# A change to a kernel

A Trainium2 kernel in raw Bass. Each change is traced through the code before it is run; then its result is given, and at the end why.

## The inputs

The reference program's inputs, by name, type and shape:

~~~text
L0_attn_x: float32 [4, 2048, 512]
L0_attn_W_in: float32 [2048, 512]
L0_attn_conv_w: float32 [1024, 1, 4]
L0_attn_conv_b: float32 [1024]
L0_attn_W_B: float32 [64, 1024]
L0_attn_W_C: float32 [1024, 64]
L0_attn_D_param: float32 [1024]
L0_attn_W_out: float32 [512, 1024]
L0_attn_ln_gamma: float32 [512]
L0_attn_ln_beta: float32 [512]
L0_ffn_gate_w: float32 [8, 512]
L0_ffn_ln_gamma: float32 [512]
L0_ffn_ln_beta: float32 [512]
L0_ffn_fc1s: float32 [8, 2048, 512]
L0_ffn_b1s: float32 [8, 2048]
L0_ffn_fc2s: float32 [8, 512, 2048]
L0_ffn_b2s: float32 [8, 512]
~~~

## The kernel

This version passes the check below. Parts that the changes do not touch are left out, as marked.

~~~python
from contextlib import ExitStack
import concourse.bass as bass
from concourse import mybir
from concourse.alu_op_type import AluOpType as ALU
F32 = mybir.dt.float32
F32R = mybir.dt.float32r
BF16 = mybir.dt.bfloat16
U32 = mybir.dt.uint32
ACT = mybir.ActivationFunctionType
AX = mybir.AxisListType
RADD = bass.bass_isa.ReduceOp.add
P = 128
N, D, C, S, E, F = 8192, 512, 1024, 64, 8, 2048
SEQ = 2048
TB = 512
NB = N // TB
BPS = SEQ // TB
J = TB // P
NT = N // P
KD = D // P
NC_ = C // P
NW = 2 * NC_
FT = F // P
CAP = N // E
XW = D + E
EPS = 1e-5
DECAY, INPUT_FACTOR = 0.95, 0.05
LO = 32
HI = CAP // LO
GATE_GAP = 808
EXPERT_GAP = 240
class Counts:
    def __init__(self, nc, stack):
        self.nc, self.stack, self.counts = nc, stack, []
    def count(self, name, start=1):
        c = self.stack.enter_context(self.nc.semaphore(name))
        self.counts.append((c, start))
        return c
    def tick(self, name):
        return self.stack.enter_context(self.nc.semaphore(name))
    def start(self, sp):
        for c, start in self.counts:
            sp.sem_inc(c, start)
class Mem:
    def __init__(self, nc, stack, counts):
        self.nc, self.stack, self.counts = nc, stack, counts
        self.count, self.tick = counts.count, counts.tick
        self.ends_at = {}
    def sb(self, name, shape, dt=F32):
        tile = self.stack.enter_context(self.nc.sbuf_tensor(name, shape, dt))
        self.ends_at[name] = self.nc.sbuf_base
        return tile
    def over(self, name, end, size, shape, dt=F32):
        return self.nc.alloc_sbuf_tensor_at(name, shape, dt, offset=end - size)
def f(ap):
    return ap.bitcast(F32)
class RowEnds:
# ... lines 58 to 92 left out
    def load_x(self, sp, b, j, first_turn=False):
        if not first_turn:
            sp.wait_ge(self.c_fin, (b - 1) * J + j + 1 + 1)
        sp.dma_start(self.x_rows[j][:, :], self.x[b, j]).then_inc(self.c_xt[j], 16)
    def store(self, sp, b, j):
        sp.wait_ge(self.c_fin, b * J + j + 1 + 1)
        sp.dma_start(self.out[b, j], self.res[j][:, :]).then_inc(self.c_st[j], 16)
# ... lines 100 to 118 left out
    def add_beta(self, pool, b, j):
        pool.wait_ge(self.c_s, b * J + j + 1 + 1)
        pool.tensor_tensor(self.x_rows[j][:, :], self.x_rows[j][:, :], self.beta[:, :],
                           ALU.add).then_inc(self.c_sb, 1)
# ... lines 123 to 138 left out
        dve.wait_ge(self.c_po, n + 1 + 1)
        dve.wait_ge(self.c_mv, b * J + 1)
        dve.bn_stats(self.stats[:, j, :], self.res[j][:, :]).then_inc(self.c_bn, 1)
        dve.wait_ge(self.c_bn, n + 1 + 1)
        dve.wait_ge(self.c_rs, b + 1)
        dve.wait_ge(self.c_fin, b * J + 1)
        dve.sem_inc(self.d_tick, 1)
        dve.bn_aggr(self.mv[:, j, :], self.stats[:, j, :]).then_inc(self.c_mv, 1)
    def scale(self, dve, b, j):
        n = b * J + j
        dve.wait_ge(self.c_mv, (b + 1) * J + 1)
        dve.wait_ge(self.c_g, n + 1)
        dve.scalar_tensor_tensor(out=self.res[j][:, :], in0=self.res[j][:, :], scalar=self.mv[:, j, 0:1],
                                 in1=self.gamma[:, :], op0=ALU.subtract, op1=ALU.mult).then_inc(self.c_g, 1)
    def finish(self, dve, b, j):
        n = b * J + j
        dve.wait_ge(self.c_g, n + 1 + 1)
        dve.wait_ge(self.c_rs, b + 1 + 1)
        dve.wait_ge(self.c_sb, n + 1 + 1)
        dve.scalar_tensor_tensor(out=self.res[j][:, :], in0=self.res[j][:, :], scalar=self.rstd[:, j:j + 1],
                                 in1=self.x_rows[j][:, :], op0=ALU.mult, op1=ALU.add).then_inc(self.c_fin, 1)
class Between:
    def __init__(self, m):
        self.c_in_low = m.count("g_wl")
        self.c_gate_rows = m.count("g_gd")
        self.c_xt_store = [m.count(f"g_xs{i}") for i in range(4)]
        self.c_row_end = m.count("g_nb")
        self.c_gate_t = m.count("g_t")
        self.c_scores = m.count("g_se")
        self.c_small_in = m.count("g_win")
        self.c_small_low = m.count("g_sl")
        self.c_tanh = m.count("g_ta")
        self.c_gates = m.count("g_v")
        self.c_th = m.count("m_th")
        self.c_tl = m.count("m_tl")
        self.c_t = m.count("m_t")
        self.c_cv = m.count("m_cv")
        self.c_ho = m.count("m_ho")
        self.c_list_out = m.count("l_out")
class MixerWeights:
    def __init__(self, m):
        self.wb = m.sb("wb", [P, NC_, 2 * S], F32R)
        self.wc_hh = m.sb("wc_hh", [P, C], F32R)
        self.wc_lh = m.sb("wc_lh", [P, C], F32R)
        self.cw = m.sb("cw", [P, NC_, 4])
        self.cb = m.sb("cb", [P, NC_])
        self.dp = m.sb("dp", [P, NC_])
def stage_gate(mem, t, gates, ident, w, ends, ew, banks, sums):
    R = 4
    NG = NB // R
    m = mem
    xt = [m.sb(f"g_x{i}", [P, J, D]) for i in range(R)]
    xnt = [m.sb(f"g_xnt{i}", [P, KD, TB]) for i in range(R)]
    m.sb("g_gap", [P, GATE_GAP])
    gv = m.sb("g_gv", [P, J, E])
    stats = m.sb("g_stats", [P, J, 6])
    mv = [m.sb(f"g_mv{i}", [P, J, 2]) for i in range(2)]
    std = m.sb("g_std", [P, J])
    rstd = [m.sb(f"g_rstd{i}", [P, J]) for i in range(2)]
    shift = [m.sb(f"g_shift{i}", [P, J]) for i in range(2)]
    half = m.sb("g_half", [P, J])
    sc_t = m.sb("g_sc_t", [E, TB])
    tanh = m.sb("g_tanh", [P, J * E])
    gw = m.sb("g_gw", [P, KD, E])
    staged2 = m.over("g_staged2", ends.xn_end, J * D * 4, [P, 4, TB])
    pt = banks[0:KD]
    pst = banks[6][0:E, :]
    psc = banks[7][:, 0:J * E]
    w_raw = ends.res
    w_h, w_l = ew.w1, ew.w2
    c_id = m.count("g_id")
    c_gw = m.count("g_gw_in")
    c_x = [m.count(f"g_x_in{i}") for i in range(R)]
    c_raw = ends.c_raw
    c_wh = m.count("g_wh")
    c_wl = sums.c_in_low
    c_gd = sums.c_gate_rows
    c_xs = sums.c_xt_store
    c_bn = m.count("g_bn")
    c_mv = m.count("g_mv_set")
    c_eps = m.count("g_eps")
    c_rs = m.count("g_rs")
    c_nb = sums.c_row_end
    c_xn = m.count("g_xn")
    c_t = sums.c_gate_t
    c_tc = m.count("g_tc")
    c_th, c_tl = sums.c_th, sums.c_tl
    c_se = sums.c_scores
    c_sr = m.count("g_sr")
    c_sc = m.count("g_sc")
    c_win = sums.c_small_in
    c_sh = m.count("g_sh")
    c_sl = sums.c_small_low
    c_ta = sums.c_tanh
    c_v = sums.c_gates
    p_tick, d_tick = ends.p_tick, ends.d_tick
    t_tick = m.tick("g_ttick")
    x_v = t["x"].rearrange("(b j p) d -> b p j d", p=P, j=J)
    gd_v = t["gate_rows"].rearrange("(b j p) e -> b p j e", p=P, j=J)
    xs_v = t["xt_rows"].rearrange("b p (k n) -> b p k n", k=KD)
    def at(b):
        return 0 if type(b) is int and b == NB - 1 else b + 1
    def store(sp, b):
        sp.wait_ge(c_v, b * 2 + 1 + 1)
        sp.dma_start(gd_v[at(b)], gv[:, :, :]).then_inc(c_gd, 16)
    def gate_values(dve, b):
        dve.wait_ge(c_ta, b + 1 + 1)
        dve.wait_ge(c_gd, 16 * b + 1)
        half_tanh = tanh[:, :].rearrange("p (j e) -> p j e", e=E)
        dve.tensor_scalar(gv[:, :, :], half_tanh, 1.0, 0.5, ALU.add, ALU.mult).then_inc(c_v, 1)
        dve.tensor_scalar(gates[:, :, bass.ds(at(b) * J, J)], tanh[:, :].rearrange("p (j e) -> p e j", e=E),
                          1.0, 0.5, ALU.add, ALU.mult).then_inc(c_v, 1)
    def turn_scores(pe, b):
        pe.wait_ge(c_sr, b + 1 + 1)
        pe.wait_ge(c_ta, b + 1)
        pe.sem_inc(t_tick, 1)
        for j in range(J):
            last = pe.transpose(psc[:, j * E:(j + 1) * E], sc_t[:, j * P:(j + 1) * P],
                                ident[0:E, 0:E])
        last.then_inc(c_sc, 1)
    def turn_tanh(act, b):
        act.wait_ge(c_sc, b + 1 + 1)
        act.wait_ge(c_v, b * 2 + 1)
        act.activation(tanh[:, :], psc, ACT.Tanh).then_inc(c_ta, 1)
    def end_store(sp):
        store(sp, NB - 1)
    def end_values(dve):
        gate_values(dve, NB - 1)
    def end_scores(pe):
        turn_scores(pe, NB - 1)
    def end_tanh(act):
        turn_tanh(act, NB - 1)
    def sync(sp):
        def load_raw(b, i, first=False):
            if not first:
                sp.wait_ge(c_wl, b - R + 1 + 1)
            sp.dma_start(w_raw[i][:, :], t["w_in"][:, bass.ds(b, 1), :].rearrange("p o d -> p (o d)")
                         ).then_inc(c_raw[i], 16)
        def load_x(b, i):
            sp.dma_start(xt[i][:, :, :], x_v[at(b)]).then_inc(c_x[i], 16)
        def store_xt(b, i):
            sp.wait_ge(c_tc, (b + 1) * KD + 1)
            sp.dma_start(xs_v[at(b)], xnt[i][:, :, :]).then_inc(c_xs[i], 16)
        def group(h, first=False, last=False):
            for i in range(R):
                b = h * R + i
                sp.wait_ge(c_t, (b + 1) * KD + 1)
                load_x(NB - R + i if last else b + R, i)
                if not (first and i == 0):
                    store(sp, b - 1)
                store_xt(b, i)
                load_raw(NB - R + i if last else b + R, i)
        load_x(0, 0)
        sp.dma_start(gw[:, :, :], t["gate_w"]).then_inc(c_gw, 16)
        load_x(1, 1)
        m.counts.start(sp)
        for i in range(2, R):
            load_x(i, i)
        for i in range(R):
            load_raw(i, i, True)
        group(0, first=True)
        with sp.Fori(1, NG - 2) as h:
            group(h)
        sp.dma_start(staged2[0:S, 0:2, :], t["w_c"]).then_inc(c_win, 16)
        sp.dma_start(staged2[S:P, 0:2, :], t["w_c"]).then_inc(c_win, 16)
        sp.dma_start(staged2[:, 2, :], t["w_b"]).then_inc(c_win, 16)
        group(NG - 2, last=True)
        sp.dma_start(w.cw[:, :, :], t["conv_w"]).then_inc(c_win, 16)
        sp.dma_start(w.cb[:, :], t["conv_b"]).then_inc(c_win, 16)
        sp.dma_start(w.dp[:, :], t["d_param"]).then_inc(c_win, 16)
        sp.dma_start(ends.gamma[:, :], t["ln_g"].to_broadcast([P, D])).then_inc(c_win, 16)
        sp.dma_start(ends.beta[:, :], t["ln_b"].to_broadcast([P, D])).then_inc(c_win, 16)
        for i in range(R):
            store(sp, NB - R + i - 1)
            if i < R - 1:
                store_xt(NB - R + i, i)
    def gpsimd(pool):
        pool.wait_ge(c_id, 0 + 1)
        pool.memset(ident[:, :], 0.0).then_inc(c_id, 1)
        pool.memset(half[:, :], -0.5).then_inc(c_id, 1)
        pool.wait_ge(c_id, 2 + 1)
        pool.affine_select(out=ident[:, :], in_=ident[:, :], compare_op=ALU.not_equal, fill=1.0,
                           base=0, pattern=[[-1, P]], channel_multiplier=1).then_inc(c_id, 1)
        def turn(b, i):
            here = bass.ds(at(b) * J, J)
            pool.wait_ge(c_mv, (b + 1) * J + 1)
            pool.wait_ge(c_rs, b + 1)
            if type(b) is not int or b >= 2:
                pool.wait_ge(c_xn, (b - 1) * J + 1)
            pool.sem_inc(p_tick, 1)
            pool.tensor_scalar(std[:, :], mv[i % 2][:, :, 1], EPS, None, ALU.add).then_inc(c_eps, 1)
            pool.wait_ge(c_eps, b + 1 + 1)
            pool.tensor_tensor(rstd[i % 2][:, :], std[:, :], half[:, :], ALU.pow).then_inc(c_rs, 1)
            pool.wait_ge(c_rs, b + 1 + 1)
            pool.tensor_tensor(shift[i % 2][:, :], mv[i % 2][:, :, 0], rstd[i % 2][:, :],
                               ALU.mult).then_inc(c_nb, 1)
            pool.wait_ge(c_nb, 4 * b + 1 + 1)
            pool.sem_inc(p_tick, 1)
            pool.tensor_scalar(shift[i % 2][:, :], shift[i % 2][:, :], -1.0, None, ALU.mult).then_inc(c_nb, 1)
            pool.wait_ge(c_nb, 4 * b + 2 + 1)
            pool.sem_inc(p_tick, 1)
            pool.tensor_copy(ends.row_scale[:, here], rstd[i % 2][:, :]).then_inc(c_nb, 1)
            pool.tensor_copy(ends.row_shift[:, here], shift[i % 2][:, :]).then_inc(c_nb, 1)
        def w_low(b, i):
            tile = bass.ds(b, 1)
            pool.wait_ge(c_wh, b + 1 + 1)
            pool.sem_inc(p_tick, 1)
            pool.tensor_tensor(w_l[:, tile, :].rearrange("p o d -> p (o d)"), w_raw[i][:, :],
                               f(w_h[:, tile, :]).rearrange("p o d -> p (o d)"),
                               ALU.subtract).then_inc(c_wl, 1)
        for i in range(R):
            turn(i, i)
            w_low(i, i)
        with pool.Fori(1, NG - 1) as h:
            for i in range(R):
                turn(h * R + i, i)
                w_low(h * R + i, i)
        for i in range(R):
            turn(NB - R + i, i)
            w_low(NB - R + i, i)
        pool.wait_ge(c_sh, 2 + 1)
        pool.tensor_tensor(w.wc_lh[0:S, :], staged2[0:S, 0:2, :].rearrange("p a b -> p (a b)"),
                           f(w.wc_hh[0:S, :]), ALU.subtract).then_inc(c_sl, 1)
        pool.wait_ge(c_sh, 3 + 1)
        pool.tensor_tensor(w.wb[:, :, S:2 * S], staged2[:, 3, :].rearrange("p (c s) -> p c s", s=S),
                           f(w.wb[:, :, 0:S]), ALU.subtract).then_inc(c_sl, 1)
    def vector(dve):
        def statistics(b, h, i):
            dve.wait_ge(c_x[i], h * 16 + 16 + 1)
            dve.wait_ge(c_mv, b * J + 1)
            for j in range(J):
                dve.bn_stats(stats[:, j, :], xt[i][:, j, :]).then_inc(c_bn, 1)
            dve.wait_ge(c_bn, (b + 1) * J + 1)
            if type(b) is not int or b >= 2:
                dve.wait_ge(c_nb, (b - 1) * 4 + 1)
                dve.wait_ge(c_xn, (b - 1) * J + 1)
            dve.sem_inc(d_tick, 1)
            for j in range(J):
                dve.bn_aggr(mv[i % 2][:, j, :], stats[:, j, :]).then_inc(c_mv, 1)
        def normalise(b, i):
            dve.wait_ge(c_rs, b + 1 + 1)
            for j in range(J):
                dve.tensor_scalar(xt[i][:, j, :], xt[i][:, j, :], mv[i % 2][:, j, 0:1],
                                  rstd[i % 2][:, j:j + 1], ALU.subtract, ALU.mult).then_inc(c_xn, 1)
        def group(h, first=False, last=False):
            for i in range(R):
                b = h * R + i
                normalise(b, i)
                if first and i == 0:
                    statistics(1, 0, 1)
                if not (last and i >= R - 2):
                    statistics(b + 2, h + 1 if i >= R - 2 else h, (i + 2) % R)
                if not (first and i == 0):
                    gate_values(dve, b - 1)
        statistics(0, 0, 0)
        group(0, first=True)
        with dve.Fori(1, NG - 1) as h:
            group(h)
        dve.wait_ge(c_win, 48 + 1)
        dve.tensor_scalar(staged2[:, 3, :], staged2[:, 2, :], INPUT_FACTOR, None,
                          ALU.mult).then_inc(c_id, 1)
        group(NG - 1, last=True)
        for k in range(KD):
            dve.wait_ge(c_th, k + 1 + 1)
            dve.tensor_tensor(ew.yt_l[0][:, k, :], pt[k][:, :], f(ew.yt_h[0][:, k, :]),
                              ALU.subtract).then_inc(c_tl, 1)
    def tensor(pe):
        def group(h, first=False):
            for i in range(R):
                b = h * R + i
                pe.wait_ge(c_xn, (b + 1) * J + 1)
                for k in range(KD):
                    pe.wait_ge(c_tc, ((b - 1) * KD + k + 1 if not (first and i == 0) else 0) + 1)
                    for j in range(J):
                        last = pe.transpose(pt[k][:, j * P:(j + 1) * P],
                                            xt[i][:, j, k * P:(k + 1) * P], ident[:, :])
                    last.then_inc(c_t, 1)
                if not (first and i == 0):
                    turn_scores(pe, b - 1)
                pe.wait_ge(c_sr, b + 1)
                for k in range(KD):
                    pe.wait_ge(c_tc, b * KD + k + 1 + 1)
                    pe.matmul(pst, gw[:, k, :], xnt[i][:, k, :], start=(k == 0),
                              stop=(k == KD - 1)).then_inc(c_se, 1)
        pe.wait_ge(c_id, 3 + 1)
        pe.wait_ge(c_gw, 16 + 1)
        group(0, first=True)
        with pe.Fori(1, NG) as h:
            group(h)
    def scalar(act):
        def w_high(b, h, i):
            act.wait_ge(c_raw[i], h * 16 + 16 + 1)
            tile = bass.ds(b, 1)
            act.copy(w_h[:, tile, :].rearrange("p o d -> p (o d)"), w_raw[i][:, :]).then_inc(c_wh, 1)
        def group(h, first=False, last=False):
            for i in range(R):
                b = h * R + i
                if last and i == R - 1:
                    w_high(b, h, i)
                if not first:
                    act.wait_ge(c_xs[i], h * 16 + 1)
                for k in range(KD):
                    act.wait_ge(c_t, b * KD + k + 1 + 1)
                    act.copy(xnt[i][:, k, :], pt[k][:, :]).then_inc(c_tc, 1)
                    if last and i == R - 1:
                        act.copy(ew.yt_h[0][:, k, :], pt[k][:, :]).then_inc(c_th, 1)
                if not (first and i == 0):
                    turn_tanh(act, b - 1)
                if not (last and i == R - 1):
                    w_high(b, h, i)
                act.wait_ge(c_se, (b + 1) * KD + 1)
                act.wait_ge(c_sc, b + 1)
                act.copy(sc_t[:, :], pst).then_inc(c_sr, 1)
        group(0, first=True)
        with act.Fori(1, NG - 1) as h:
            group(h)
        act.wait_ge(c_win, 48 + 1)
        act.copy(w.wc_hh[:, :], staged2[:, 0:2, :].rearrange("p a b -> p (a b)")).then_inc(c_sh, 1)
        act.copy(w.wc_lh[S:P, :], staged2[S:P, 0:2, :].rearrange("p a b -> p (a b)")).then_inc(c_sh, 1)
        act.wait_ge(c_id, 4 + 1)
        act.copy(w.wb[:, :, 0:S], staged2[:, 3, :].rearrange("p (c s) -> p c s", s=S)).then_inc(c_sh, 1)
        group(NG - 1, last=True)
    return sync, gpsimd, vector, tensor, scalar, end_store, end_values, end_scores, end_tanh
class Experts:
    def __init__(self, m, t, ends):
        self.t = t
        self.w1 = m.sb("w_h", [P, NW, D], F32R)
        self.w2 = m.sb("w_l", [P, NW, D], F32R)
        self.w1r = m.over("w1r", m.ends_at["w_h"], FT * D * 4, [P, FT, D])
        self.w2r = m.over("w2r", m.ends_at["w_l"], FT * D * 4, [P, FT, D])
        self.yt_h = [m.sb("xt_h", [P, KD, TB], F32R)]
        self.yt_l = [m.sb("xt_l", [P, KD, TB], F32R)]
        self.rows = m.sb("rows", [P, J, XW])
        self.gamma = m.sb("f_ln_g", [P, D])
        self.beta = m.sb("f_ln_b", [P, D])
        self.idx = m.sb("idx", [P, (2 * E + 1) * J], U32)
        self.idx_c = [m.sb(f"idx_c{i}", [P, J], U32) for i in range(2)]
        self.kept = [m.sb(f"kept{i}", [P, J, E]) for i in range(2)]
        self.stats = m.sb("f_stats", [P, J, 6])
        self.mv = m.sb("f_mv", [P, J, 2])
        self.std = m.sb("f_std", [P, J])
        self.rstd = m.sb("f_rstd", [P, J])
        self.c_w = [m.count(f"f_w{i}") for i in range(FT)]
        self.c_small = m.count("f_small")
        self.c_idx = m.count("f_idx")
        self.c_ga = [m.tick(f"f_ga{j}") for j in range(J)]
        self.c_sc = [m.tick(f"f_sc{j}") for j in range(J)]
        self.c_ix = m.count("f_ix")
        self.c_kp = m.count("f_kp")
        self.c_bn = m.count("f_bn")
        self.c_mv = m.count("f_mv")
        self.c_eps = m.count("f_eps")
        self.c_rs = m.count("f_rs")
        self.c_g = m.count("f_g")
        self.c_nm = m.count("f_nm")
        self.p_tick, self.d_tick = ends.p_tick, ends.d_tick
    def load(self, sp, e, i):
        sp.dma_start(self.w1r[:, i, :], self.t["fc1"][e, i]).then_inc(self.c_w[i], 16)
        sp.dma_start(self.w2r[:, i, :], self.t["fc2"][e, i]).then_inc(self.c_w[i], 16)
    def take_list(self, pool, g, i):
        pool.wait_ge(self.c_idx, 16 + 1)
        pool.sem_inc(self.p_tick, 1)
        pool.tensor_copy(self.idx_c[i][:, :], self.idx[:, bass.ds(g * J, J)]).then_inc(self.c_ix, 1)
    def gather(self, pool, g, j, i=0):
        pool.wait_ge(self.c_ix, g + 1 + 1)
        pool.wait_ge(self.c_kp, g + 1)
        pool.sem_inc(self.p_tick, 1)
        pool.indirect_dma_start(
            out=self.rows[:, j, 0:D], out_offset=None, in_=self.t["x"][:, :],
            in_offset=bass.IndirectOffsetOnAxis(ap=self.idx_c[i][:, j:j + 1], axis=0),
        ).then_inc(self.c_ga[j], 16)
    def gather_gates(self, pool, g, j, i=0):
        pool.wait_ge(self.c_mv, (g + 1) * J + 1)
        pool.sem_inc(self.p_tick, 1)
        pool.indirect_dma_start(
            out=self.rows[:, j, D:XW], out_offset=None, in_=self.t["gate_rows"][:, :],
            in_offset=bass.IndirectOffsetOnAxis(ap=self.idx_c[i][:, j:j + 1], axis=0),
        ).then_inc(self.c_ga[j], 16)
    def inverse_std(self, pool, g, half):
        for j in range(J):
            n = g * J + j
            pool.wait_ge(self.c_mv, n + 1 + 1)
            pool.wait_ge(self.c_rs, n + 1)
            pool.sem_inc(self.p_tick, 1)
            pool.tensor_scalar(self.std[:, j:j + 1], self.mv[:, j, 1:2], 1.0 + EPS, EPS * EPS, ALU.mult,
                               ALU.add).then_inc(self.c_eps, 1)
            pool.wait_ge(self.c_eps, n + 1 + 1)
            pool.tensor_tensor(self.rstd[:, j:j + 1], self.std[:, j:j + 1], half[:, 0:1],
                               ALU.pow).then_inc(self.c_rs, 1)
    def statistics(self, dve, g, j):
        n = g * J + j
        dve.wait_ge(self.c_ga[j], 32 * g + 16)
        dve.wait_ge(self.c_mv, n + 1)
        dve.bn_stats(self.stats[:, j, :], self.rows[:, j, 0:D]).then_inc(self.c_bn, 1)
        dve.wait_ge(self.c_bn, n + 1 + 1)
        dve.wait_ge(self.c_nm, g * J + 1)
        dve.sem_inc(self.d_tick, 1)
        dve.bn_aggr(self.mv[:, j, :], self.stats[:, j, :]).then_inc(self.c_mv, 1)
    def normalise(self, dve, g, j):
        n = g * J + j
        dve.wait_ge(self.c_small, 16 * 2 + 1)
        dve.wait_ge(self.c_rs, n + 1 + 1)
        dve.wait_ge(self.c_mv, n + 1 + 1)
        dve.wait_ge(self.c_g, n + 1)
        dve.scalar_tensor_tensor(out=self.rows[:, j, 0:D], in0=self.rows[:, j, 0:D], scalar=self.mv[:, j, 0:1],
                                 in1=self.gamma[:, :], op0=ALU.subtract, op1=ALU.mult).then_inc(self.c_g, 1)
        dve.wait_ge(self.c_g, n + 1 + 1)
        dve.scalar_tensor_tensor(out=self.rows[:, j, 0:D], in0=self.rows[:, j, 0:D], scalar=self.rstd[:, j:j + 1],
                                 in1=self.beta[:, :], op0=ALU.mult, op1=ALU.add).then_inc(self.c_nm, 1)
    def keep(self, dve, g, i):
        for j in range(J):
            dve.wait_ge(self.c_ga[j], 32 * (g + 1))
        dve.tensor_copy(self.kept[i][:, :, :], self.rows[:, :, D:XW]).then_inc(self.c_kp, 1)
ROUNDS = 3
BISECT_BLOCKS = 9
assert ROUNDS * BISECT_BLOCKS >= 26
PREFIX_BLOCK = BISECT_BLOCKS
SLOT_BLOCK = PREFIX_BLOCK + 1
HOT_BLOCK = SLOT_BLOCK + 1
HOT_BLOCKS = 4
HOT_AT = (0, 1, 2, 3, 3, 4, 5, 6)
PLACE_AT = (0, 1, 2, 3, 4, 4, 5, 6)
NONE = 4096.0
EG = P // HI
TQ = NT // (HOT_BLOCKS * len(HOT_AT))
LAST = NB - 1
assert HOT_BLOCK + HOT_BLOCKS == LAST
class Lists:
    def __init__(self, m, gates, thr, slots_d, ew, sums):
        EN = E * NT
        self.gates, self.thr, self.slots_d, self.ew = gates, thr, slots_d, ew
        self.gt = m.sb("l_gt", [P, EN], BF16)
        self.eq = m.sb("l_eq", [P, EN], BF16)
        self.run_gt = m.sb("l_run_gt", [P, EN])
        self.run_eq = m.sb("l_run_eq", [P, EN])
        self.hi = m.sb("l_hi", [P, E, NT], BF16)
        self.lo = m.sb("l_lo", [P, E, NT], BF16)
        self.lo1 = [m.sb(f"l_lo1_{i}", [P, TQ, E, LO], BF16) for i in range(2)]
        self.both = m.sb("l_both", [P, 2, EG * 2 * LO])
        self.token_f = m.over("l_token_f", m.ends_at["l_lo1_0"], TQ * E * LO * 2, [P, 2, LO])
        self.token = m.over("l_token", m.ends_at["l_lo1_1"], TQ * E * LO * 2, [P, 2, LO], U32)
        self.total = m.sb("l_total", [P, E])
        self.before = m.sb("l_before", [P, P], BF16)
        self.ones = m.sb("l_ones", [P, P], BF16)
        self.one = m.sb("l_one", [P, 1])
        self.digit = m.sb("l_digit", [P, LO], BF16)
        self.tile_no = m.sb("l_tile", [P, NT])
# ... lines 586 to 615 left out
    def by_expert(self, ap):
        return ap.rearrange("p (e r) -> p e r", e=E)
    def done(self, dve, ins):
        ins.then_inc(self.c_v, 1)
        self.v += 1
        dve.wait_ge(self.c_v, self.v + 1)
    def masks(self, dve):
        thr_b = self.thr[:, :].rearrange("p (e o) -> p e o", o=1).to_broadcast([P, E, NT])
        dve.tensor_tensor(self.by_expert(self.gt[:, :]), self.gates[:, :, :], thr_b, ALU.is_gt).then_inc(self.c_mask, 1)
        dve.tensor_tensor(self.by_expert(self.eq[:, :]), self.gates[:, :, :], thr_b,
                          ALU.is_equal).then_inc(self.c_mask, 1)
# ... lines 627 to 636 left out
    def minus_own(self, dve, pb, run):
        dve.tensor_tensor(run[:, :], run[:, :], pb[:, :], ALU.subtract).then_inc(self.c_pu, 1)
    def plus_before(self, dve, pb, n, run):
        dve.wait_ge(self.c_pre, n + 1)
        dve.wait_ge(self.c_pu, n - 1 + 1)
        dve.tensor_tensor(run[:, :], run[:, :], pb[:, :], ALU.add).then_inc(self.c_pu, 1)
    def gt_running(self, dve, pb):
        self.running(dve, pb, 1, self.run_gt)
        self.done(dve, dve.tensor_copy(self.total[:, :],
                                       self.by_expert(self.run_gt[:, :])[:, :, NT - 1:NT].rearrange("p e o -> p (e o)")))
        self.minus_own(dve, pb, self.run_gt)
    def eq_running(self, dve, pb):
        self.running(dve, pb, 3, self.run_eq)
        self.minus_own(dve, pb, self.run_eq)
    def add_total(self, dve):
        dve.wait_ge(self.c_pu, 4 + 1)
        total = self.total[:, :].rearrange("p (e o) -> p e o", o=1).to_broadcast([P, E, NT])
        self.done(dve, dve.tensor_tensor(self.by_expert(self.run_eq[:, :]), self.by_expert(self.run_eq[:, :]), total,
                                         ALU.add))
    def only_kept(self, dve, n, run, mask):
        dve.wait_ge(self.c_pu, n + 1)
        self.done(dve, dve.scalar_tensor_tensor(out=run[:, :], in0=run[:, :], scalar=NONE, in1=mask[:, :],
                                                op0=ALU.subtract, op1=ALU.mult))
    def slots(self, dve):
        self.done(dve, dve.scalar_tensor_tensor(out=self.run_gt[:, :], in0=self.run_gt[:, :], scalar=NONE,
                                                in1=self.run_eq[:, :], op0=ALU.add, op1=ALU.add))
        self.done(dve, dve.tensor_copy(self.slot_i, self.run_gt[:, :]))
    def digits(self, dve):
        self.done(dve, dve.tensor_scalar(self.hi_i, self.slot_i, 5, None, ALU.logical_shift_right))
        self.done(dve, dve.tensor_scalar(self.slot_i, self.slot_i, LO - 1, None, ALU.bitwise_and))
    def digits_out(self, dve):
        self.done(dve, dve.tensor_copy(self.hi[:, :, :], self.by_expert(self.hi_i)))
        self.done(dve, dve.tensor_copy(self.lo[:, :, :], self.by_expert(self.slot_i)))
    def one_hot(self, dve, i):
        digits = self.digit[:, :].rearrange("p (a b l) -> p a b l", a=1, b=1).to_broadcast([P, TQ, E, LO])
        def spread(x):
            tiles = x[:, :, i * TQ:(i + 1) * TQ]
            return tiles.rearrange("p e (t o) -> p t e o", o=1).to_broadcast([P, TQ, E, LO])
# ... lines 675 to 724 left out
def stage_mixer(mem, t, gates, thr, ident, w, ends, ew, banks, sums, slots_d, gate_ends):
    TAPS = 3
    SG = 5
    WO = 4
# ... lines 729 to 798 left out
    def sync(sp):
        def load_rows(b):
            sp.dma_start(next_x, t["xt_rows"][b]).then_inc(c_rows, 16)
        def load_raw(c):
            if c >= 4:
                sp.wait_ge(c_wl, c - 4 + 1 + 1)
            sp.dma_start(w_raw[c % 4][:, :], t["w_out"][:, c, :]).then_inc(c_win[c % 4], 16)
        def store_wo(c):
            sp.wait_ge(c_wl, c + 1 + 1)
            sp.dma_start(wo_d[c], f(wo[:, c % WO, :, :])).then_inc(c_ws, 16)
        def turn(b):
            sp.wait_ge(c_tl, (b + 1) * KD + 1)
            load_rows(b + 1)
            for j in range(J):
                ends.store(sp, b - 1, j)
                ends.load_x(sp, b, j)
        def expert_tile(b, i):
            sp.wait_ge(c_ag, b * NW + i + 1 + 1)
            ew.load(sp, 0, i)
# ... lines 818 to 834 left out
        for i in range(4):
            sp.wait_ge(sums.c_xt_store[i], 16 * (NB // 4 - i // 3) + 1)
        load_rows(1)
        sp.wait_ge(sums.c_in_low, NW + 1)
# ... lines 839 to 853 left out
    def gpsimd(pool):
# ... lines 855 to 865 left out
        def w_low(c):
            pool.wait_ge(c_wh, c + 1 + 1)
            pool.tensor_tensor(wo[:, c % WO, 1, :], w_raw[c % 4][:, :], f(wo[:, c % WO, 0, :]),
                               ALU.subtract).then_inc(c_wl, 1)
        def halo_in(b, c, first_turn=False):
            n = b * NC_ + c
            if c == 0 and not first_turn:
                pool.wait_ge(c_hh, 2 * b + 1)
                pool.wait_ge(c_hl, b + 1)
                pool.wait_ge(c_car, b + 1)
            if not (first_turn and c < 2):
                pool.wait_ge(c_cv, TAPS * (n - 1) + 1)
                pool.wait_ge(c_ho, n - 1 + 1)
# ... lines 879 to 886 left out
        def new_sequence(b):
            pool.wait_ge(c_hi, NC_ * b + 1)
            pool.wait_ge(c_ho, NC_ * b + 1)
            pool.sem_inc(p_tick, 1)
            pool.tensor_copy(halo[:, :, :].rearrange("p c o -> p (c o)"), zeros[:, :]).then_inc(c_h0, 1)
        def load_wo(b, c):
            pool.wait_ge(c_ws, 16 * NC_ + 1)
            pool.wait_ge(c_o, b * NC_ + c - WO + 1 + 1)
            pool.sem_inc(p_tick, 1)
            pool.dma_start(wo[:, c % WO, :, :], wo_d[c]).then_inc(c_wo[c % WO], 16)
        def turn(b, last=False):
            halo_in(b, 0)
            halo_in(b, 1)
            for c in range(WO):
                load_wo(b, c)
            for c in range(NC_):
                halo_out(b, c)
                if c + 2 < NC_:
                    halo_in(b, c + 2)
                if last and c == 3:
                    pool.wait_ge(c_tl, (LAST + 1) * KD + 1)
                    pool.wait_ge(sums.c_gate_rows, 16 * NB + 1)
                    ew.take_list(pool, 0, 0)
                if last and c >= 4:
                    ew.gather(pool, 0, c - 4)
            pool.wait_ge(c_ul, (b + 1) * NC_ + 1)
            ends.twice_scale(pool, b - 1)
            for j in range(J):
                ends.add_beta(pool, b - 1, j)
            ends.inverse_std(pool, b - 1)
            if last:
                ew.inverse_std(pool, 0, ends.half)
                for j in range(J):
                    ew.gather_gates(pool, 0, j)
            for c in range(WO, NC_):
                load_wo(b, c)
        new_sequence(0)
        pool.wait_ge(c_h0, 1 + 1)
        halo_in(0, 0, True)
        halo_in(0, 1, True)
        for c in range(NC_):
            halo_out(0, c)
            if c + 2 < NC_:
                halo_in(0, c + 2, True)
        for c in range(NC_):
            w_low(c)
        ls.constants(pool, c_set, 7)
        with pool.Fori(1, BPS) as b:
            turn(b)
        with pool.Fori(1, NB // BPS - 1) as q:
            new_sequence(q * BPS)
            pool.wait_ge(c_h0, q + 1 + 1)
            pool.sem_inc(p_tick, 1)
            with pool.Fori(0, BPS) as r:
                turn(q * BPS + r)
        new_sequence(NB - BPS)
        pool.wait_ge(c_h0, NB // BPS + 1)
        pool.sem_inc(p_tick, 1)
        with pool.Fori(NB - BPS, LAST) as b:
            turn(b)
        turn(LAST, last=True)
    def scalar(act):
        def w_high(c):
            act.wait_ge(c_win[c % 4], 16 * (NW // 4 + c // 4 + 1) + 1)
            if c >= WO:
                act.wait_ge(c_o, c - WO + 1 + 1)
                act.wait_ge(c_ws, 16 * WO + 1)
            act.copy(wo[:, c % WO, 0, :], w_raw[c % 4][:, :]).then_inc(c_wh, 1)
        def t_high(b, k):
            if k == 0:
                act.wait_ge(c_rows, 16 * (b + 1) + 1)
                act.wait_ge(c_ag, (b + 1) * NW + 1)
            act.copy(xt_h[:, k, :], next_x[:, k * TB:(k + 1) * TB]).then_inc(c_th, 1)
        def group_high(k):
            act.wait_ge(c_t, k + 1 + 1)
            act.copy(xt_h[:, k, :], ring[k % 2][:, :]).then_inc(c_th, 1)
        def in_a(b, c, first_turn=False):
            n = b * NC_ + c
            if not (first_turn and c < 2):
                act.wait_ge(c_cv, TAPS * (n - 1) + 1)
                act.wait_ge(c_ho, n - 1 + 1)
            act.wait_ge(c_ag, b * NW + c + 1 + 1)
            act.copy(xin[c % 2][:, 3:3 + TB], ring[c % 2][:, :]).then_inc(c_x, 1)
            act.wait_ge(c_yl, b * NC_ + 1)
            act.activation(u[:, c, :], ring[c % 2][:, :], ACT.Identity, bias=w.cb[:, c:c + 1],
                           scale=w.cw[:, c, 3:4]).then_inc(c_ev, 1)
        def u_pair(b, c):
            n = b * NC_ + c
            act.wait_ge(c_cv, TAPS * (n + 1) + 1)
            act.activation(u[:, c, :], u[:, c, :], ACT.Silu).then_inc(c_u, 1)
            act.wait_ge(c_u, n + 1 + 1)
            if c < 2:
                act.wait_ge(c_o, b * NC_ + 1)
            else:
                act.wait_ge(c_b, n - 1 + 1)
            act.copy(u_h[c % 2][:, :], u[:, c, :]).then_inc(c_uh, 1)
        def in_g(b, c):
            n = b * NC_ + c
            act.wait_ge(c_y2, b * NC_ + 1 if c < SG else n - SG + 1 + 1)
            act.wait_ge(c_ag, b * NW + NC_ + c + 1 + 1)
            act.activation(sg[:, c % SG, :], ring[c % 2][:, :], ACT.Silu).then_inc(c_ev, 1)
        def h_high(b):
            if type(b) is int and b == 0:
                act.wait_ge(sums.c_gates, 2 * NB + 1)
                act.wait_ge(sums.c_gate_rows, 16 * NB + 1)
            act.wait_ge(c_c, b * NC_ + 1)
            act.wait_ge(c_h, b + 1 + 1)
            act.copy(h_hh[:, :], h).then_inc(c_hh, 1)
            act.copy(h_hl[0:S, :], h[0:S, :]).then_inc(c_hh, 1)
        def y_high(b, c):
            n = b * NC_ + c
            act.wait_ge(c_o, b * NC_ + 1 if c < 2 else n - 1 + 1)
            act.wait_ge(c_y2, n + 1 + 1)
            act.copy(y_h[c % 2][:, :], u[:, c, :]).then_inc(c_yh, 1)
        def turn(b, first_turn=False, hot=None, last=False):
            def side(c):
                if hot is not None:
                    for k, at in enumerate(HOT_AT):
                        if at == c:
                            ls.numbers(act, hot * len(HOT_AT) + k)
            for c in range(NC_):
                in_a(b, c, first_turn)
                if first_turn and c == 0:
                    end_tanh(act)
                if c >= 1:
                    u_pair(b, c - 1)
            in_g(b, 0)
            u_pair(b, NC_ - 1)
            in_g(b, 1)
            if not first_turn:
                ends.sum_rows(act, b - 1, 0)
                ends.sum_rows(act, b - 1, 1)
            in_g(b, 2)
            h_high(b)
            if not first_turn:
                ends.sum_rows(act, b - 1, 2)
                ends.sum_rows(act, b - 1, 3)
            in_g(b, 3)
            if first_turn:
                w_high(0)
                w_high(1)
            in_g(b, 4)
            y_high(b, 0)
            in_g(b, 5)
            side(0)
            y_high(b, 1)
            if first_turn:
                w_high(2)
                w_high(3)
            in_g(b, 6)
            side(1)
            y_high(b, 2)
            if first_turn:
                w_high(4)
            in_g(b, 7)
            side(2)
            y_high(b, 3)
            side(3)
            if first_turn:
                w_high(5)
            for k in range(KD):
                y_high(b, 4 + k)
                side(4 + k)
                if first_turn and k < 2:
                    w_high(6 + k)
                if not last:
                    t_high(b, k)
                elif k >= 1:
                    group_high(k - 1)
                ends.normal_rows(act, b, k)
            if last:
                group_high(KD - 1)
        act.wait_ge(sums.c_small_in, 16 * 8 + 1)
        act.wait_ge(sums.c_small_low, 2 + 1)
        act.wait_ge(sums.c_row_end, 4 * NB + 1)
        act.wait_ge(c_set, 7 + 1)
        turn(0, True)
        with act.Fori(1, HOT_BLOCK) as b:
            turn(b)
        for k in range(HOT_BLOCKS):
            turn(HOT_BLOCK + k, hot=k)
        turn(LAST, last=True)
    def vector(dve):
        dve.wait_ge(sums.c_small_in, 16 * 8 + 1)
        dve.wait_ge(c_set, 7 + 1)
        def t_low(n, k, last=False):
            dve.wait_ge(c_th, n + 1 + 1)
            dve.tensor_tensor(xt_l[:, k, :], ring[k % 2][:, :] if last else next_x[:, k * TB:(k + 1) * TB],
                              f(xt_h[:, k, :]), ALU.subtract).then_inc(c_tl, 1)
        def conv(b, c):
            n = b * NC_ + c
            x_ = xin[c % 2]
            dve.wait_ge(c_hi, n + 1 + 1)
            dve.wait_ge(c_ev, b * NW + c + 1 + 1)
            for q in range(1, TAPS + 1):
                dve.wait_ge(c_cv, TAPS * n + q - 1 + 1)
                dve.scalar_tensor_tensor(out=u[:, c, :], in0=x_[:, 3 - q:3 - q + TB],
                                         scalar=w.cw[:, c, 3 - q:4 - q], in1=u[:, c, :],
                                         op0=ALU.mult, op1=ALU.add).then_inc(c_cv, 1)
        def u_low(b, c):
            dve.wait_ge(c_uh, b * NC_ + c + 1 + 1)
            dve.tensor_tensor(u_l[c % 2][:, :], u[:, c, :], f(u_h[c % 2][:, :]),
                              ALU.subtract).then_inc(c_ul, 1)
        def scan(b):
            dve.wait_ge(c_b, (b + 1) * NC_ + 1)
            dve.wait_ge(c_ho, (b + 1) * NC_ + 1)
            dve.wait_ge(c_hh, 2 * b + 1)
            dve.wait_ge(c_hl, b + 1)
            dve.wait_ge(c_car, b + 1)
            dve.tensor_tensor_scan(h, decay[:, 0:1].to_broadcast([P, TB]), pb[:, :], carry[:, 0:1],
                                   ALU.mult, ALU.add).then_inc(c_h, 1)
            dve.wait_ge(c_h, b + 1 + 1)
            dve.tensor_copy(carry[:, :], h[:, TB - 1:TB]).then_inc(c_car, 1)
        def h_low(b):
            dve.wait_ge(c_hh, 2 * b + 1 + 1)
            dve.tensor_tensor(h_hl[S:P, :], h[0:S, :], f(h_hh[0:S, :]), ALU.subtract).then_inc(c_hl, 1)
        def y_turn(b, c):
            n = b * NC_ + c
            dve.wait_ge(c_c, n + 1 + 1)
            dve.scalar_tensor_tensor(out=u[:, c, :], in0=u[:, c, :], scalar=w.dp[:, c:c + 1],
                                     in1=pc[:, :], op0=ALU.mult, op1=ALU.add).then_inc(c_y1, 1)
            dve.wait_ge(c_ev, b * NW + NC_ + c + 1 + 1)
            dve.wait_ge(c_y1, n + 1 + 1)
            dve.tensor_tensor(u[:, c, :], u[:, c, :], sg[:, c % SG, :], ALU.mult).then_inc(c_y2, 1)
        def y_low(b, c):
            dve.wait_ge(c_yh, b * NC_ + c + 1 + 1)
            dve.tensor_tensor(y_l[c % 2][:, :], u[:, c, :], f(y_h[c % 2][:, :]),
                              ALU.subtract).then_inc(c_yl, 1)
        def count(n):
            dve.wait_ge(c_cand, n + 1 + 1)
            dve.wait_ge(c_cnt, n + 1)
            dve.tensor_tensor(ge, gates[:, :, :],
                              cand[:, :].rearrange("p (e o) -> p e o", o=1).to_broadcast([P, E, NT]),
                              ALU.is_ge).then_inc(c_ge, 1)
            dve.wait_ge(c_ge, n + 1 + 1)
            dve.tensor_reduce(cnt[:, :], ge, AX.X, ALU.add).then_inc(c_cnt, 1)
        def halve(n):
            dve.wait_ge(c_tot, n + 1 + 1)
            dve.tensor_scalar(gain[:, :], pb[:, 0:E], float(CAP), step[:, 0:1],
                              ALU.is_ge, ALU.mult).then_inc(c_gain, 1)
            dve.wait_ge(c_gain, n + 1 + 1)
            dve.tensor_tensor(thr[:, :], thr[:, :], gain[:, :], ALU.add).then_inc(c_thr, 1)
            dve.tensor_scalar(step[:, :], step[:, :], 0.5, None, ALU.mult).then_inc(c_thr, 1)
            dve.wait_ge(c_thr, 2 * n + 2 + 1)
            dve.tensor_scalar(cand[:, :], thr[:, :], step[:, 0:1], None, ALU.add).then_inc(c_cand, 1)
        def bisect(b, c):
            if c in (3, 5, 7):
                halve(b * ROUNDS + c // 2 - 1)
            if c in (1, 3, 5):
                count(b * ROUNDS + c // 2)
        def prefix(c):
            if c == 1:
                dve.wait_ge(c_thr, 2 * ROUNDS * BISECT_BLOCKS + 1)
                dve.wait_ge(c_cnt, ROUNDS * BISECT_BLOCKS + 1)
                dve.wait_ge(c_set, 13 + 1)
                ls.masks(dve)
            if c == 3:
                ls.gt_running(dve, pb)
            if c == 6:
                ls.plus_before(dve, pb, 2, ls.run_gt)
        def slots(c):
            if c == 1:
                ls.only_kept(dve, 2, ls.run_gt, ls.gt)
            if c == 3:
                ls.eq_running(dve, pb)
            if c == 6:
                ls.plus_before(dve, pb, 4, ls.run_eq)
            if c == 7:
                ls.add_total(dve)
                ls.only_kept(dve, 4, ls.run_eq, ls.eq)
        def hots(k, c):
            if k == 0 and c == 0:
                ls.slots(dve)
                ls.digits(dve)
                ls.digits_out(dve)
            for i, at in enumerate(HOT_AT):
                if at == c:
                    ls.one_hot(dve, k * len(HOT_AT) + i)
            if c == NC_ - 1:
                ls.gather_up(dve, pb, k)
            if c == NC_ - 1 and k == HOT_BLOCKS - 1:
                ls.tokens(dve)
        def expert_rows(c):
            if c < 2:
                ew.statistics(dve, 0, 2 * c)
                ew.statistics(dve, 0, 2 * c + 1)
            if 1 <= c < 1 + J:
                ew.normalise(dve, 0, c - 1)
            if c == J:
                ew.keep(dve, 0, 0)
        def turn(b, with_end, side, lag=0):
            for c in range(NC_):
                conv(b, c)
                if c == 0 and not with_end:
                    end_values(dve)
                if c >= 1:
                    u_low(b, c - 1)
            u_low(b, NC_ - 1)
            if with_end:
                for j in range(J):
                    ends.take(dve, b - 1, j)
            scan(b)
            h_low(b)
            if with_end:
                for j in range(J):
                    ends.statistics(dve, b - 1, j)
            for c in range(NC_):
                y_turn(b, c)
                if with_end and c < J:
                    ends.scale(dve, b - 1, c)
                if with_end and c == J:
                    ends.finish(dve, b - 1, J - 1)
                if 5 + lag <= c:
                    t_low((b + 1) * KD + c - 5 - lag, c - 5 - lag, lag > 0)
                y_low(b, c)
                if with_end and c < J - 1:
                    ends.finish(dve, b - 1, c)
                side(c)
            for k in range(NC_ - 5 - lag, KD):
                t_low((b + 1) * KD + k, k, lag > 0)
        def new_sequence(b):
            dve.wait_ge(c_car, b + 1)
            dve.wait_ge(c_h, b + 1)
            dve.memset(carry[:, :], 0.0).then_inc(c_car0, 1)
# ... lines 1211 to 1235 left out
    def tensor(pe):
# ... lines 1237 to 1264 left out
        def out_share(b, c, first_turn):
# ... lines 1266 to 1270 left out
            for j in range(J):
                if c == 0 and not first_turn:
                    pe.wait_ge(c_po, (b - 1) * J + j + 1 + 1)
                r = slice(j * P, (j + 1) * P)
# ... lines 1275 to 1279 left out
        def transposes(k):
            for j in range(J):
                last = pe.transpose(ring[k % 2][:, j * P:(j + 1) * P], rows[:, j, k * P:(k + 1) * P],
                                    ident[:, :])
            last.then_inc(c_t, 1)
# ... lines 1285 to 1292 left out
        def tally(b, c):
            n = b * ROUNDS + c // 2
            pe.wait_ge(c_cnt, n + 1 + 1)
            pe.matmul(pb[:, 0:E], ones, cnt[:, :], start=True, stop=True).then_inc(c_tot, 1)
        def bisect(b, c):
            if c in (1, 3, 5):
                tally(b, c)
# ... lines 1300 to 1313 left out
        def hots(k, c):
            for i, at in enumerate(PLACE_AT):
                if at == c:
                    ls.place(pe, pb, k * len(HOT_AT) + i, i == 0, i == len(HOT_AT) - 1)
        def turn(b, first_turn, side, last=False):
            for c in range(NC_):
                in_step(b, c)
                if c == 0 and first_turn:
                    end_scores(pe)
                if c >= 3:
                    if c == 3:
                        gate_pb(b)
                        if first_turn:
                            pe.wait_ge(sums.c_tanh, NB + 1)
                            pe.wait_ge(sums.c_small_low, 2 + 1)
                    share_b(b, c - 3)
            in_step(b, 8)
            share_b(b, 5)
            in_step(b, 9)
            share_b(b, 6)
            in_step(b, 10)
            share_b(b, 7)
            in_step(b, 11)
            in_step(b, 12)
            chan(b, 0)
            in_step(b, 13)
            chan(b, 1)
            in_step(b, 14)
            out_share(b, 0, first_turn)
            side(0)
            chan(b, 2)
            in_step(b, 15)
            for c in range(1, NC_):
                out_share(b, c, first_turn)
                side(c)
                if last and c >= 4:
                    next_turn(b, c - 4)
                if c + 2 < NC_:
                    chan(b, c + 2)
        def gate_pb(b):
            if type(b) is not int or b <= BISECT_BLOCKS:
                pe.wait_ge(c_gain, b * ROUNDS + 1)
            elif b == SLOT_BLOCK:
# ... lines 1357 to 1370 left out
def stage_experts(mem, t, ident, ends, ew, banks, sums):
    G = 2 * E
    T_AT = (9, 11, 13, 14)
    m = mem
    def slot(name):
        return m.sb(name, [P, D], F32R)
# ... lines 1377 to 1439 left out
    def gpsimd(pool):
        def hold():
            pool.sem_inc(p_tick, 1)
        pool.wait_ge(sums.c_cv, 3 * all_out + 1)
        for j in range(J):
            pool.dma_start(first[:, j, :], t["b1"][:, 0:FT]).then_inc(c_sc[j], 16)
        pool.memset(b1[:, E * FT:(E + 1) * FT], 0.0).then_inc(c_pad, 1)
        def gather(g, i):
            for j in range(J):
                pool.wait_ge(c_sc[j], 16 * (g - 1) + 16)
            ew.take_list(pool, g, i)
            pool.wait_ge(c_t, g * KD + 1)
            for j in range(J):
                ew.gather(pool, g, j, i)
        def gather_gates(g, i):
            for j in range(J):
                ew.gather_gates(pool, g, j, i)
        def scatter(g, i):
            for j in range(J):
                pool.wait_ge(c_sc[j], 16 * g + 16)
                pool.wait_ge(ends.c_st[j], 16 * NB + 1)
            for j in range(J):
                pool.wait_ge(c_rw, g * J + j + 1 + 1)
                hold()
                pool.indirect_dma_start(
                    out=t["out"][:, :], in_=res[j][:, :], in_offset=None, compute_op=ALU.add,
                    out_offset=bass.IndirectOffsetOnAxis(ap=idx_c[i][:, j:j + 1], axis=0),
                ).then_inc(c_sc[j], 16)
        pool.wait_ge(sums.c_t, KD + 1)
        ends.twice_scale(pool, NB - 1)
        for j in range(J):
            ends.add_beta(pool, NB - 1, j)
        ends.inverse_std(pool, NB - 1)
        with pool.Fori(0, E) as e:
            for i in range(2):
                g = 2 * e + i
                gather(g + 1, 1 - i)
                ew.inverse_std(pool, g + 1, ends.half)
                gather_gates(g + 1, 1 - i)
                scatter(g, i)
        for j in range(J):
            pool.wait_ge(c_sc[j], 16 * G + 16)
    def scalar(act):
        def w_high(n, s):
            act.copy(w1h[s % 4][:, :], w1r[:, s % FT, :]).then_inc(c_wh, 1)
            act.copy(w2h[s % 4][:, :], w2r[:, s % FT, :]).then_inc(c_wh, 1)
        def t_high(g, k, i):
            act.wait_ge(c_t, g * KD + k + 1 + 1)
            act.copy(yt_h[i][:, k, :], pt[k % 2][:, :]).then_inc(c_th, 1)
# ... lines 1489 to 1516 left out
    def vector(dve):
# ... lines 1518 to 1522 left out
        def t_low(g, k, i):
            dve.wait_ge(c_th, g * KD + k + 1 + 1)
            dve.tensor_tensor(yt_l[i][:, k, :], pt[k % 2][:, :], f(yt_h[i][:, k, :]),
                              ALU.subtract).then_inc(c_tl, 1)
        def keep(g, i):
            dve.wait_ge(c_rw, (g - 1) * J + 1)
            ew.keep(dve, g, i)
        def bias(g, e, i):
            dve.wait_ge(c_ge, (g - 1) * FT + 1 if type(g) is not int or g else 1)
            dve.sem_inc(d_tick, 1)
            dve.tensor_copy(b1c[i][:, :], b1[:, bass.ds(e * FT, FT)]).then_inc(c_b1, 1)
# ... lines 1534 to 1586 left out
        def three(dst, ah, al, bh, bl, start, stop):
            pe.matmul(dst, ah, bh, start=start, stop=False)
            pe.matmul(dst, ah, bl, start=False, stop=False)
            return pe.matmul(dst, al, bh, start=False, stop=stop)
# ... lines 1591 to 1631 left out
def build(nc, t):
    t["gate_rows"] = nc.dram_tensor("gate_rows", (N, E), F32, kind="Internal").ap()
    t["xt_rows"] = nc.dram_tensor("xt_rows", (NB, P, KD * TB), F32, kind="Internal").ap()
    t["wo_halves"] = nc.dram_tensor("wo_halves", (C, 2, D), F32, kind="Internal").ap()
    slots_d = nc.dram_tensor("slots", (E * HI, LO), U32, kind="Internal").ap()
    with ExitStack() as stack:
        counts = Counts(nc, stack)
        m = Mem(nc, stack, counts)
        banks = [stack.enter_context(nc.psum_tensor(f"bank{i}", [P, TB], F32)) for i in range(8)]
# ... lines 1641 to 1644 left out
        sums = Between(m)
# ... lines 1646 to 1657 left out
            def _(sp):
                gate[0](sp)
                mixer[0](sp)
                experts[0](sp)
            @block.gpsimd
            def _(pool):
                gate[1](pool)
                mixer[1](pool)
                experts[1](pool)
            @block.vector
            def _(dve):
                gate[2](dve)
                mixer[2](dve)
                experts[2](dve)
            @block.tensor
            def _(pe):
                gate[3](pe)
                mixer[3](pe)
                experts[3](pe)
            @block.scalar
            def _(act):
                gate[4](act)
                mixer[4](act)
                experts[4](act)
SHAPES = {
# ... lines 1683 to 1686 left out
def kernel(**i):
# ... lines 1688 to 1691 left out
    def by_channel(v):
        return v.reshape(NC_, P, -1).transpose(1, 0, 2)
# ... lines 1694 to 1714 left out
    t = {k: nc.dram_tensor(f"{k}_in", s, F32, kind="ExternalInput").ap() for k, s in SHAPES.items()}
    t["out"] = nc.dram_tensor("out_dram", (N, D), F32, kind="ExternalOutput").ap()
# ... lines 1717 to 1720 left out
~~~

## The check

Each version is built for the chip and then run in the instruction-level simulator with its race detector on. The run must end, and the outputs must be finite and agree with the reference within bounds. A version can fail by a data race, a semaphore race, a deadlock, NaN or inf, wrong values, a read of memory that it has not written, or a refusal by the build. The simulator fills memory that was never written with NaN and refuses most reads of bytes that still belong to an earlier tile.

## Change 1, to the kernel above

~~~diff
--- before.py
+++ after.py
@@ -276,9 +276,6 @@
                          ).then_inc(c_raw[i], 16)
         def load_x(b, i):
             sp.dma_start(xt[i][:, :, :], x_v[at(b)]).then_inc(c_x[i], 16)
-        def store_xt(b, i):
-            sp.wait_ge(c_tc, (b + 1) * KD + 1)
-            sp.dma_start(xs_v[at(b)], xnt[i][:, :, :]).then_inc(c_xs[i], 16)
         def group(h, first=False, last=False):
             for i in range(R):
                 b = h * R + i
@@ -286,7 +283,6 @@
                 load_x(NB - R + i if last else b + R, i)
                 if not (first and i == 0):
                     store(sp, b - 1)
-                store_xt(b, i)
                 load_raw(NB - R + i if last else b + R, i)
         load_x(0, 0)
         sp.dma_start(gw[:, :, :], t["gate_w"]).then_inc(c_gw, 16)
@@ -310,8 +306,6 @@
         sp.dma_start(ends.beta[:, :], t["ln_b"].to_broadcast([P, D])).then_inc(c_win, 16)
         for i in range(R):
             store(sp, NB - R + i - 1)
-            if i < R - 1:
-                store_xt(NB - R + i, i)
     def gpsimd(pool):
         pool.wait_ge(c_id, 0 + 1)
         pool.memset(ident[:, :], 0.0).then_inc(c_id, 1)
@@ -442,6 +436,9 @@
                     act.copy(xnt[i][:, k, :], pt[k][:, :]).then_inc(c_tc, 1)
                     if last and i == R - 1:
                         act.copy(ew.yt_h[0][:, k, :], pt[k][:, :]).then_inc(c_th, 1)
+                if not (last and i == R - 1):
+                    act.wait_ge(c_tc, (b + 1) * KD + 1)
+                    act.dma_start(xs_v[at(b)], xnt[i][:, :, :]).then_inc(c_xs[i], 16)
                 if not (first and i == 0):
                     turn_tanh(act, b - 1)
                 if not (last and i == R - 1):
@@ -1059,6 +1056,8 @@
         act.wait_ge(sums.c_small_in, 16 * 8 + 1)
         act.wait_ge(sums.c_small_low, 2 + 1)
         act.wait_ge(sums.c_row_end, 4 * NB + 1)
+        for i in range(4):
+            act.wait_ge(sums.c_xt_store[i], 16 * (NB // 4 - i // 3) + 1)
         act.wait_ge(c_set, 7 + 1)
         turn(0, True)
         with act.Fori(1, HOT_BLOCK) as b:
~~~

### Trace

1. Hunks.
- `sync`: `store_xt` deleted, and with it SP's wait on c_tc and the DMA from `xnt[i]` to `xs_v[at(b)]`.
- `sync.group`: the call between `store` and `load_raw` removed.
- Tail of `sync`: the three calls for b = 12, 13, 14 removed.
- `scalar.group`: after the four copies, ACT waits c_tc >= (b+1)*KD+1 and issues the same DMA, incrementing c_xs[i] by 16, except for the last block.
- Mixer `scalar`: four waits on `sums.c_xt_store[i]` before turn 0.

2. Store count. NG = 4 and R = 4. Formerly SP stored b = 0..3, then 4..7 in the loop `sp.Fori(1, NG - 2)`, 8..11 in `group(NG - 2, last=True)`, and 12..14 in the tail: 15 stores. ACT now stores in group(0), in `act.Fori(1, NG - 1)` with h = 1 and 2, and in group(3) for i = 0..2: again 15. Destinations are at(b) = b+1, so 1..15. With the start of 1, c_xs[0..2] end at 65 and c_xs[3] at 49. Both mixer waits ask for `16 * (NB // 4 - i // 3) + 1`, which is 65, 65, 65, 49. The counts are met exactly.

3. Can the ACT DMA read `xnt[i]` before the copies land? FIFO dispatch alone would not prove completion. The copies carry `.then_inc(c_tc, 1)`. For b = 0 the wait is for 5 (start 1 plus four copies); for b = 6, 29; for b = 14, 61. No later c_tc copy has been issued at that point, so only those copies can meet it. `act.wait_ge(c_tc, (b + 1) * KD + 1)` closes it.

4. Can ACT refill `xnt[i]` while its store still reads? At h = 1, `act.wait_ge(c_xs[i], h * 16 + 1)` asks for 17: the first store in full. At h = 3 it asks for 49. Only one store per c_xs[i] is in flight, so the mixing of partial DMA increments that the Trainium skill's DMA page warns of cannot arise here. PE's reads of the same tile are covered by `act.wait_ge(c_se, (b + 1) * KD + 1)`.

5. Does c_xs receive its start of 1 safely? SP still runs `m.counts.start(sp)`. ACT's first DMA follows a c_t wait that needs c_t's own start. `Between` creates c_xt_store before c_gate_t, and `start` walks the list in that order, so c_xs is already raised. Every wait needs all the contributions anyway.

6. Legality. The DMA page of the Trainium skill puts plain copies from SP or ACT on the hardware path. Source is SBUF F32, destination DRAM F32, no cast, and the shape is the old one. In the loop at(b) runs from 5 to 12, within NB = 16; b comes from ACT's own loop register, as it does in `w_high`.

7. What did SP lose with its c_tc wait? In `group`, `load_x` is guarded by c_t and `load_raw` by c_wl on its own line. The c_win loads go to weight buffers that the printed gate code does not use earlier. At the end, `store(sp, 14)` waits on c_v, whose DVE increment follows c_ta, then c_sc, then PE's `turn_scores(14)`. PE reaches that after `pe.wait_ge(c_tc, (b - 1) * KD + k + 1 + 1)` in block 15, so block 14's copies are still known complete to SP. That closes the lost knowledge through another chain.

8. Cycles? ACT's new wait depends only on its own earlier copies, and those need c_t and older stores. SP no longer stands between a store and the next fill. PE's matmuls need c_tc, already incremented before the wait. `turn_tanh` follows with unchanged conditions. The mixer waits need stores issued earlier on ACT, which wait for nothing later. No cycle forms.

9. Reader of `xt_rows` and reuse of gate memory. SP still waits all four c_xt_store values before `load_rows(1)`. ACT gains the same waits before any mixer write. Mixer addresses and some Pool and SP lines (855 to 865, 818 to 834) are left out. Knowledge that a store finished came only from c_xs before and still does, with the same totals, so unseen waits keep their meaning.

10. ACT formerly learned of SP progress through c_xs. Its uses remain explicit: c_raw for `w_high`, c_v for tanh, c_sc for `sc_t`, c_win for staged2. Nothing depended on the implied order.

11. No fault stands. The riskiest new access is ACT's DMA read of `xnt[i]` against the copies on either side, closed by the c_tc wait before it and the c_xs wait before the refill. A pass is forecast.

Verdict before the run: it passes the check (chance of passing: 91 in 100).

### Result

The version passed the check. It also gave the right result on a Trainium2 chip.

## Why change 1 passed

A near version failed with a data race:

~~~text
RaceCondition: Single-core race (core 0)
WRITE(u) without proper synchronization with prior op READ(g_xnt0) that updates g_xs0 to 65, but this WRITE only waited on g_xs0 >= 49. The prior op is SDMA packets on HWDGE queue of Activation (qActDynamicHW) engines 0,1,2,3,4,5,6,7,8,9,10,11,12,13,14,15 (#12 on engine 0).
Prior Instruction I-12755 : ACT DMACopy wait:S[g_tc]>=53 out=[dt.float32@xt_rows_set+3407872:[[2048, 128], [1, 2048]]] in=[dt.float32@g_xnt0_set:[[2048, 128], [1, 2048]]] queue=qActDynamicHW mode=Copy oob_is_err=True cce_op=AluOpType.bypass single_packet=False ant_dge_precooked=True  update:S[g_xs0]+=16
[cut]
~~~

From that version to this one:

~~~diff
--- before.py
+++ after.py
@@ -1057,4 +1057,6 @@
         act.wait_ge(sums.c_small_low, 2 + 1)
         act.wait_ge(sums.c_row_end, 4 * NB + 1)
+        for i in range(4):
+            act.wait_ge(sums.c_xt_store[i], 16 * (NB // 4 - i // 3) + 1)
         act.wait_ge(c_set, 7 + 1)
         turn(0, True)
~~~

Moving the `xt_rows` stores to ACT can leave the last reads of `xnt[0]` to `xnt[2]` in flight when the mixer reuses that memory. The exposed place is ACT's own mixer write to `u`, `act.activation(u[:, c, :], ...)` in `in_a`, likely the WRITE(u) of the message. Issuing a DMA on ACT's queue does not order later ACT writes behind its read; per the Trainium skill's DMA page, the ordering available is the full semaphore count.

The line that keeps it right is `act.wait_ge(sums.c_xt_store[i], 16 * (NB // 4 - i // 3) + 1)`. For i = 0 it asks for 65: start 1 plus four stores of 16.

The near version lacks only these two lines. Its message fits: the prior DMA waits `S[g_tc]>=53`, which is (b + 1) * 4 + 1 for b = 12, writes block at(12) = 13 of `xt_rows` (offset 3407872 = 13 * 262144), and raises g_xs0 to 65, while the write "only waited on g_xs0 >= 49". That 49 is ACT's last gate wait, `h * 16 + 1` at h = 3. SP's own wait on the same counts, before `load_rows(1)`, did not order ACT's write. The rule comes from the message and the DMA page.

The trace in hindsight. The forecast was right, and steps 2 and 9 decided it: 15 stores, totals 65, 65, 65, 49, and the added waits standing before any ACT mixer write. Recounted, c_xs[3] gets three stores, 1 + 48 = 49, as step 2 has it. Step 9's "ACT gains the same waits before any mixer write" is the real closure, though it did not name `u` over `g_xnt0`; mixer addresses are left out. Step 11 ranked the c_tc and refill waits as the riskiest place; the near run shows the exposed place was the reuse after the gate stage. One sentence of step 9 is false: "Knowledge that a store finished came only from c_xs before". The near version keeps the c_xs totals and every left-out wait and still raced, so before the change something else ordered ACT's write behind the last stores; it is inferred that this was the gate-row stores, issued behind them on SP's queue and known to ACT through c_gd and c_v. Only the added waits, not the unseen ones, make up for that. The pass settles, for the simulator, the left-out mixer lines that step 9 left open; the chip run gave the right result too.

To carry over. When a DMA store moves to another issuing queue, check that each engine that next overwrites its source memory, the issuing engine included, knows the last store complete, by a wait for its full semaphore count or through another chain of waits, not only by the count of the last refill.
